# A change to a kernel

A Trainium2 kernel in Tile for eight cores. Each change is traced through the code before it is run; then its result is given, and at the end why.

## The inputs

From the reference program:

~~~python
kernel_name = 'mk_seq_postln_d1_jaxref_r4_db6922'
~~~

The reference program's inputs, by name, type and shape, before any split over the cores:

~~~text
L0_attn_x: bfloat16 [4, 1024, 256]
L0_attn_W_DQ: bfloat16 [256, 64]
L0_attn_W_UQ: bfloat16 [64, 256]
L0_attn_W_QR: bfloat16 [64, 128]
L0_attn_W_DKV: bfloat16 [256, 64]
L0_attn_W_UK: bfloat16 [64, 256]
L0_attn_W_UV: bfloat16 [64, 256]
L0_attn_W_KR: bfloat16 [256, 8]
L0_attn_W_O: bfloat16 [256, 256]
L0_ffn_Wg: bfloat16 [256, 8]
L0_ffn_W1: bfloat16 [8, 256, 512]
L0_ffn_b1: bfloat16 [8, 512]
L0_ffn_W2: bfloat16 [8, 512, 256]
L0_ffn_b2: bfloat16 [8, 256]
~~~

## The kernel

This version passes the check below. Lines that stand in the diff are not repeated here, as marked.

~~~python
import math
import ml_dtypes
import numpy as np
from concourse import bass, mybir
BF = mybir.dt.bfloat16
# ... lines 6 to 61 stand in the diff
        tc.psum_pool(name="psS", bufs=2) as psS,
# ... lines 63 to 380 stand in the diff
                    ev[:], ob[:].rearrange("p a b -> p (a b)"), remote_sem=rv, repeat="R p f -> S p R f"
# ... lines 382 to 401 stand in the diff
~~~

## The check

Each version is built for the chip and then run in the instruction-level simulator with its race detector on. The run must end, and the outputs must be finite and agree with the reference within bounds. A version can fail by a data race, a semaphore race, a deadlock, NaN or inf, wrong values, a read of memory that it has not written, or a refusal by the build. The simulator fills memory that was never written with NaN and refuses most reads of bytes that still belong to an earlier tile. Tile gives a tile its slot at its first write; tiles of one tag take their slots in the order in which the code first writes them, while other ready work may be reordered; a deadlock over slots is found when the kernel is built.

## Change 1, to the kernel above

~~~diff
--- before.py
+++ after.py
@@ -6,56 +6,45 @@
 F32 = mybir.dt.float32
 ACTF = mybir.ActivationFunctionType
 ALU = mybir.AluOpType
-AX = mybir.AxisListType
 S, D, H, E, F = 1024, 256, 16, 8, 512
 NQ = S // 2
 EPS = 1e-5
 CSC = 1.0 / math.sqrt(24.0)
 def input_shard_spec():
     return {"L0_attn_x": (("core_a", "core_b"), None, None)}
-def _consts():
+def _tables():
     bf = ml_dtypes.bfloat16
-    ident = np.eye(128)
-    place = np.zeros((128, 4, 128))
-    for h in range(H):
-        for d in range(8):
-            place[h * 8 + d, h // 4, 32 * (h % 4) + 16 + d] = 1.0
-    sel = np.zeros((128, 8, 128))
-    for e in range(E):
-        sel[e, e, :] = 1.0
-    krp = np.zeros((128, 128))
-    for j in range(4):
-        for d in range(8):
-            krp[64 + d, 32 * j + 16 + d] = 1.0
-    cst = np.concatenate([ident, place.reshape(128, -1), sel.reshape(128, -1), krp], 1)
-    inv = 10000.0 ** (-np.arange(0, 8, 2) / 8.0)
+    inv = np.repeat(10000.0 ** (-np.arange(0, 8, 2) / 8.0), 2)
     p = np.arange(128)[:, None]
     i = np.arange(64)[None, :]
-    par_dep = []
+    tabs = []
     for par in range(2):
-        tok = 2 * np.arange(NQ) + par
-        ang = tok[None, :] * np.repeat(inv, 2)[:, None]
-        cq = np.tile(np.cos(ang), (16, 1))
-        sq = np.tile(np.sin(ang), (16, 1))
         m = np.where(p < 64, i >= p, (i >= p - 64) if par else (i > p - 64)).astype(float)
-        kb, hf, il = np.meshgrid(np.arange(8), np.arange(2), np.arange(64), indexing="ij")
-        ktok = (2 * (64 * kb + il) + np.where(hf == 0, par, 1 - par)).reshape(-1)
-        kang = ktok[None, :] * np.repeat(inv, 2)[:, None]
-        kc = np.zeros((128, S))
-        ks = np.zeros((128, S))
-        kc[64:72] = np.cos(kang)
-        ks[64:72] = np.sin(kang)
-        par_dep.append(np.concatenate([cq, sq, m, kc, ks], 1))
-    return cst.astype(bf), np.stack(par_dep).astype(bf)
+        cols = [m]
+        for c in range(4):
+            il = np.arange(64)
+            tok = []
+            for r in range(2):
+                kb = 2 * c + r
+                tok += [2 * (64 * kb + il) + par, 2 * (64 * kb + il) + 1 - par]
+            tok = np.concatenate(tok)
+            co, si = np.ones((4, 32, 256)), np.zeros((4, 32, 256))
+            co[:, 16:24] = np.cos(tok[None] * inv[:, None])
+            si[:, 16:24] = np.sin(tok[None] * inv[:, None])
+            cols += [co.reshape(128, 256), si.reshape(128, 256)]
+        tabs.append(np.concatenate(cols, 1))
+    return np.eye(128).astype(bf), np.stack(tabs).astype(bf)
 def kernel(tc, ins, outs):
     nc = tc.nc
     out = outs[0]
-    cst_np, par_np = _consts()
-    cst_d = nc.inline_tensor(cst_np, name="kcst")
-    par_d = nc.inline_tensor(par_np, name="kpar")
+    id_np, tab_np = _tables()
+    id_d = nc.inline_tensor(id_np, name="kident")
+    tab_d = nc.inline_tensor(tab_np, name="ktab")
     pid = nc.sync.partition_id()
     par = pid % 2
     x = ins["L0_attn_x"]
+    ET = mybir.EngineType
+    V_, A_, G_, T_ = nc.vector, nc.scalar, nc.gpsimd, nc.tensor
     with (
         tc.sbuf_pool(name="w", bufs=1) as wp,
         tc.sbuf_pool(name="work", bufs=2) as kp,
@@ -63,318 +52,357 @@
         tc.psum_pool(name="psO", bufs=1) as psO,
         tc.psum_pool(name="psM", bufs=2) as psM,
         tc.psum_pool(name="psY", bufs=1) as psY,
+        tc.manual_schedule(engines={ET.PE, ET.Activation, ET.DVE, ET.Pool, ET.SP}),
     ):
-        xo = wp.tile([128, 4, D], BF, name="xo")
-        xh = wp.tile([128, 4, D], BF, name="xh")
+        def W(shape, name, dt=BF):
+            return wp.tile(shape, dt, name=name)
+        xo, xh = W([128, 4, D], "xo"), W([128, 4, D], "xh")
         xv = x[0, :, :].rearrange("(t p two) d -> two p t d", two=2, p=128)
-        nc.sync.dma_start(out=xo[:], in_=xv[bass.ds(par, 1), :, :, :])
-        nc.sync.dma_start(out=xh[:], in_=xv[bass.ds(1 - par, 1), :, :, :])
-        cst = wp.tile([128, cst_np.shape[1]], BF, name="cst")
-        nc.scalar.dma_start(out=cst[:], in_=cst_d[:, :])
-        ident = cst[:, 0:128]
-        wdq = wp.tile([128, 2, 64], BF, name="wdq")
-        nc.scalar.dma_start(out=wdq[:], in_=ins["L0_attn_W_DQ"][:, :].rearrange("(k p) n -> p k n", p=128))
-        wkv = wp.tile([128, 2, 128], BF, name="wkv")
-        nc.gpsimd.memset(wkv[:], 0.0)
-        wkr = wp.tile([128, 2, 8], BF, name="wkr")
-        wdkv = wp.tile([128, 2, 64], BF, name="wdkv")
-        nc.scalar.dma_start(out=wdkv[:], in_=ins["L0_attn_W_DKV"][:, :].rearrange("(k p) n -> p k n", p=128))
-        nc.scalar.dma_start(out=wkr[:], in_=ins["L0_attn_W_KR"][:, :].rearrange("(k p) n -> p k n", p=128))
-        wuq = wp.tile([64, 256], BF, name="wuq")
-        wqr = wp.tile([64, 128], BF, name="wqr")
-        wuk = wp.tile([64, 256], BF, name="wuk")
-        wuv = wp.tile([64, 256], BF, name="wuv")
-        nc.gpsimd.dma_start(out=wuq[:], in_=ins["L0_attn_W_UQ"][:, :])
-        nc.gpsimd.dma_start(out=wqr[:], in_=ins["L0_attn_W_QR"][:, :])
-        nc.gpsimd.dma_start(out=wuk[:], in_=ins["L0_attn_W_UK"][:, :])
-        nc.gpsimd.dma_start(out=wuv[:], in_=ins["L0_attn_W_UV"][:, :])
-        pt = wp.tile([128, par_np.shape[2]], BF, name="pt")
-        nc.sync.dma_start(out=pt[:], in_=par_d[bass.ds(par, 1), :, :])
-        cosq, sinq = pt[:, 0:512], pt[:, 512:1024]
-        mask = pt[:, 1024:1088]
-        cosk, sink = pt[:, 1088 : 1088 + S], pt[:, 1088 + S : 1088 + 2 * S]
-        wo = wp.tile([128, 2, D], BF, name="wo")
+        tab = W([128, tab_np.shape[2]], "tab")
+        mask = tab[:, 0:64]
+        def ld_x(a, b):
+            nc.sync.dma_start(out=xo[:, a:b], in_=xv[bass.ds(par, 1), :, a:b, :])
+            nc.sync.dma_start(out=xh[:, a:b], in_=xv[bass.ds(1 - par, 1), :, a:b, :])
+        ld_x(0, 1)
+        nc.sync.dma_start(out=tab[:, 0:576], in_=tab_d[bass.ds(par, 1), :, 0:576])
+        identt = W([128, 128], "identt")
+        ident = identt[:]
+        wc = W([128, 2, 128], "wc")
+        wkr = W([128, 2, 8], "wkr")
+        wuv = W([128, 256], "wuv")
+        wq = W([128, H, 32], "wq")
+        wqr = W([128, H, 32], "wqr")
+        wk = W([128, H, 32], "wk")
+        nc.scalar.dma_start(out=identt[:], in_=id_d[:, :])
+        nc.scalar.dma_start(out=wc[:, :, 0:64], in_=ins["L0_attn_W_DQ"][:, :].rearrange("(k p) n -> p k n", p=128))
+        nc.scalar.dma_start(out=wc[:, :, 64:128], in_=ins["L0_attn_W_DKV"][:, :].rearrange("(k p) n -> p k n", p=128))
+        nc.gpsimd.dma_start(out=wkr[:], in_=ins["L0_attn_W_KR"][:, :].rearrange("(k p) n -> p k n", p=128))
+        zt = W([128, 512], "zt")
+        V_.memset(zt[:], 0.0)
+        V_.memset(wq[:], 0.0)
+        V_.memset(wqr[:], 0.0)
+        G_.memset(wk[:], 0.0)
+        nc.gpsimd.dma_start(out=wq[0:64, :, 0:16], in_=ins["L0_attn_W_UQ"][:, :].rearrange("c (h d) -> c h d", d=16))
+        nc.gpsimd.dma_start(out=wq[0:64, :, 16:24], in_=ins["L0_attn_W_QR"][:, :].rearrange("c (h d) -> c h d", d=8))
+        nc.gpsimd.dma_start(out=wk[64:128, :, 0:16], in_=ins["L0_attn_W_UK"][:, :].rearrange("c (h d) -> c h d", d=16))
+        nc.scalar.dma_start(out=wuv[64:128, :], in_=ins["L0_attn_W_UV"][:, :])
+        QT = W([128, 4, 4, 4, 128], "QT")
+        V_.memset(QT[:, 0], 0.0)
+        wkp, wkpr = W([128, 2, 4, 32], "wkp"), W([128, 2, 4, 32], "wkpr")
+        V_.memset(wkp[:], 0.0)
+        V_.memset(wkpr[:], 0.0)
+        G_.memset(wuv[0:64, :], 0.0)
+        V = W([128, 8, H, 17], "V")
+        G_.memset(V[:, :, :, 16:17], 1.0)
+        Pd = [W([128, H, 128], "Pd%d" % i) for i in range(2)]
+        for i in range(2):
+            G_.memset(Pd[i][:, :, 0:64], 0.0)
+        wo = W([128, 2, D], "wo")
+        wg = W([128, 2, E], "wg")
+        b1r = W([32, 128], "b1r")
+        b2s = W([128, D], "b2s")
+        w1 = W([128, E, 2, F], "w1")
+        w2 = W([128, E, 4, D], "w2")
+        ld_x(1, 2)
+        nc.sync.dma_start(out=tab[:, 576:], in_=tab_d[bass.ds(par, 1), :, 576:])
+        ld_x(2, 4)
         nc.sync.dma_start(out=wo[:], in_=ins["L0_attn_W_O"][:, :].rearrange("(k p) n -> p k n", p=128))
-        wg = wp.tile([128, 2, E], BF, name="wg")
         nc.sync.dma_start(out=wg[:], in_=ins["L0_ffn_Wg"][:, :].rearrange("(k p) n -> p k n", p=128))
-        b1r = wp.tile([32, 128], BF, name="b1r")
         nc.sync.dma_start(out=b1r[:], in_=ins["L0_ffn_b1"][:, :].rearrange("e (t p) -> (e t) p", p=128))
-        b2s = wp.tile([8, D], BF, name="b2s")
-        nc.sync.dma_start(out=b2s[:], in_=ins["L0_ffn_b2"][:, :])
-        w1 = wp.tile([128, E, 2, F], BF, name="w1")
-        w2 = wp.tile([128, E, 4, D], BF, name="w2")
+        G_.memset(b2s[:], 0.0)
+        nc.sync.dma_start(out=b2s[0:8, :], in_=ins["L0_ffn_b2"][:, :])
         for e in range(0, E, 2):
             nc.sync.dma_start(out=w1[:, e : e + 2], in_=ins["L0_ffn_W1"][e : e + 2, :, :].rearrange("e (k p) f -> p e k f", p=128))
             nc.sync.dma_start(out=w2[:, e : e + 2], in_=ins["L0_ffn_W2"][e : e + 2, :, :].rearrange("e (k p) f -> p e k f", p=128))
+        iota8 = W([128, 8], "iota8", F32)
+        for e in range(E):
+            G_.memset(iota8[:, e : e + 1], float(e))
+        nhalf = W([128, 1], "nhalf", F32)
+        G_.memset(nhalf[:], -0.5)
+        pbp = [W([128, 128], "pbp%d" % t) for t in range(4)]
+        for t in range(4):
+            G_.memset(pbp[t][:], 0.0)
+        for t in range(1, 4):
+            G_.memset(QT[:, t], 0.0)
+        wu = psY.tile([128, 512], F32, tag="y", name="wu")
+        for _ in range(8):
+            T_.matmul(wu[:], zt[:, 0:128], zt[:], start=True, stop=True)
+        V_.tensor_scalar_mul(wqr[0:64, :, 16:24:2], wq[0:64, :, 17:24:2], -1.0)
+        V_.tensor_copy(wqr[0:64, :, 17:24:2], wq[0:64, :, 16:24:2])
         for k in range(2):
-            nc.gpsimd.tensor_copy(wkv[:, k, 0:64], wdkv[:, k, :])
-            nc.gpsimd.tensor_copy(wkv[:, k, 64:72], wkr[:, k, :])
-            nc.gpsimd.tensor_scalar_mul(wkv[:, k, 96:104:2], wkr[:, k, 1::2], -1.0)
-            nc.gpsimd.tensor_copy(wkv[:, k, 97:104:2], wkr[:, k, 0::2])
-        wqrr = wp.tile([64, 128], BF, name="wqrr")
-        nc.gpsimd.tensor_scalar_mul(wqrr[:, 0::2], wqr[:, 1::2], -1.0)
-        nc.gpsimd.tensor_copy(wqrr[:, 1::2], wqr[:, 0::2])
-        wqg = wp.tile([64, H, 32], BF, name="wqg")
-        nc.gpsimd.memset(wqg[:], 0.0)
-        nc.gpsimd.tensor_copy(wqg[:, :, 0:16], wuq[:].rearrange("c (h d) -> c h d", d=16))
-        wkg = wp.tile([72, 4, 128], BF, name="wkg")
-        nc.gpsimd.memset(wkg[:], 0.0)
-        wkgv = wkg[0:64].rearrange("c g (j d) -> c (g j) d", d=32)
-        nc.gpsimd.tensor_copy(wkgv[:, :, 0:16], wuk[:].rearrange("c (h d) -> c h d", d=16))
-        for g in range(4):
-            nc.gpsimd.tensor_copy(wkg[64:72, g, :], cst[64:72, 1664:1792])
-        xT = wp.tile([128, 2, 8, 2, 64], BF, name="xT")
-        for hf, src in ((0, xo), (1, xh)):
-            for k in range(2):
-                tp = psM.tile([128, 4, 128], BF, tag="h", name="tp")
-                for t in range(4):
-                    nc.tensor.transpose(tp[:, t, :], src[:, t, k * 128 : (k + 1) * 128], ident)
-                nc.vector.tensor_copy(xT[:, k, :, hf, :], tp[:].rearrange("p t (a i) -> p (t a) i", i=64))
-        cq_ps = psM.tile([64, 512], F32, tag="h", name="cq_ps")
-        for k in range(2):
-            nc.tensor.matmul(cq_ps[:], wdq[:, k, :], xT[:, k, :, 0, :], start=k == 0, stop=k == 1)
-        cq = wp.tile([64, 512], BF, name="cq")
-        nc.scalar.copy(cq[:], cq_ps[:])
-        ckv = wp.tile([72, S], BF, name="ckv")
-        for c in range(2):
-            kv_ps = psS.tile([128, 512], F32, tag="s", name="kv_ps")
-            for k in range(2):
-                nc.tensor.matmul(
-                    kv_ps[:], wkv[:, k, :], xT[:, k, 4 * c : 4 * c + 4].rearrange("p a b i -> p (a b i)"), start=k == 0, stop=k == 1
+            V_.tensor_copy(wkp[:, k, :, 16:24], wkr[:, k].unsqueeze(1).to_broadcast([128, 4, 8]))
+            V_.tensor_scalar_mul(wkpr[:, k, :, 16:24:2], wkr[:, k, 1::2].unsqueeze(1).to_broadcast([128, 4, 4]), -1.0)
+            V_.tensor_copy(wkpr[:, k, :, 17:24:2], wkr[:, k, 0::2].unsqueeze(1).to_broadcast([128, 4, 4]))
+        KT = W([128, 4, S], "KT")
+        def chunk(c):
+            d = {}
+            tb = tab[:, 64 + 512 * c : 64 + 512 * c + 512]
+            cosk, sink = tb[:, 0:256], tb[:, 256:512]
+            cosq = cosk.rearrange("p (r h i) -> p r h i", r=2, h=2)[:, :, 0]
+            sinq = sink.rearrange("p (r h i) -> p r h i", r=2, h=2)[:, :, 0]
+            def a():
+                tp = psM.tile([128, 2, 2, 128], BF, tag="h", name="tp")
+                for hf, src in ((0, xo), (1, xh)):
+                    for k in range(2):
+                        T_.transpose(tp[:, k, hf, :], src[:, c, k * 128 : (k + 1) * 128], ident)
+                xT = kp.tile([128, 2, 2, 2, 64], BF, tag="xT", name="xT")
+                if c == 0:
+                    V_.tensor_copy(xT[:, 0].rearrange("p r h i -> p h r i"), tp[:, 0].rearrange("p h (r i) -> p h r i", i=64))
+                    A_.copy(xT[:, 1].rearrange("p r h i -> p h r i"), tp[:, 1].rearrange("p h (r i) -> p h r i", i=64))
+                else:
+                    for k in range(2):
+                        V_.tensor_copy(xT[:, k].rearrange("p r h i -> p h r i"), tp[:, k].rearrange("p h (r i) -> p h r i", i=64))
+                d["xT"] = xT
+            def b():
+                xf = [d["xT"][:, k].rearrange("p r h i -> p (r h i)") for k in range(2)]
+                cp = psM.tile([128, 256], F32, tag="h", name="cp")
+                for k in range(2):
+                    T_.matmul(cp[:], wc[:, k, :], xf[k], start=k == 0, stop=k == 1)
+                cs = kp.tile([128, 256], BF, tag="cs", name="cs")
+                (A_.copy if c == 0 else V_.tensor_copy)(cs[:], cp[:])
+                rp = psM.tile([128, 2, 256], F32, tag="h", name="rp")
+                for i, w in enumerate((wkp, wkpr)):
+                    for k in range(2):
+                        T_.matmul(rp[:, i, :], w[:, k].rearrange("p a b -> p (a b)"), xf[k], start=k == 0, stop=k == 1)
+                r1 = kp.tile([128, 2, 256], BF, tag="r1", name="r1")
+                V_.tensor_mul(r1[:], rp[:], tb.rearrange("p (a b) -> p a b", a=2))
+                R = kp.tile([128, 256], BF, tag="R", name="R")
+                V_.tensor_add(R[:], r1[:, 0], r1[:, 1])
+                d["cs"], d["R"] = cs, R
+            def q():
+                own = d["cs"][:].rearrange("p (r h i) -> p r h i", r=2, h=2)[:, :, 0, :]
+                qs = []
+                for nm, w, tbl in (("qa", wq, cosq), ("qb", wqr, sinq)):
+                    ps = psM.tile([128, 4, 2, 64], F32, tag="h", name=nm)
+                    for g in range(4):
+                        T_.matmul(ps[:, g], w[:, 4 * g : 4 * g + 4, :].rearrange("c h d -> c (h d)"), own, start=True, stop=True)
+                    sb = kp.tile([128, 4, 2, 64], BF, tag=nm, name=nm + "s")
+                    V_.tensor_mul(sb[:], ps[:], tbl.unsqueeze(1).to_broadcast([128, 4, 2, 64]))
+                    qs.append(sb)
+                d["q"] = qs
+            def q2():
+                for j in range(4):
+                    r = slice(32 * j, 32 * j + 32)
+                    V_.tensor_add(
+                        QT[r, c, :, j, :],
+                        d["q"][0][r].rearrange("p g a b -> p g (a b)"),
+                        d["q"][1][r].rearrange("p g a b -> p g (a b)"),
+                    )
+            def k(gp):
+                def f():
+                    ps = psM.tile([128, 2, 256], F32, tag="h", name="kps")
+                    for i in range(2):
+                        g = 2 * gp + i
+                        T_.matmul(
+                            ps[:, i], wk[:, 4 * g : 4 * g + 4, :].rearrange("c h d -> c (h d)"), d["cs"][:], start=True, stop=True
+                        )
+                    V_.tensor_add(
+                        KT[:, 2 * gp : 2 * gp + 2, 256 * c : 256 * c + 256], ps[:], d["R"][:].unsqueeze(1).to_broadcast([128, 2, 256])
+                    )
+                return f
+            def v():
+                ps = psM.tile([128, 2, 256], F32, tag="h", name="vps")
+                for r in range(2):
+                    T_.matmul(ps[:, r], d["cs"][:, 128 * r : 128 * r + 128], wuv[:], start=True, stop=True)
+                (A_.copy if c == 0 else V_.tensor_copy)(
+                    V[:, 2 * c : 2 * c + 2, :, 0:16], ps[:].rearrange("p r (h d) -> p r h d", d=16)
                 )
-            sl = slice(512 * c, 512 * c + 512)
-            nc.scalar.copy(ckv[0:64, sl], kv_ps[0:64, :])
-            t1 = kp.tile([72, 512], F32, tag="kr1", name="t1")
-            t2 = kp.tile([72, 512], F32, tag="kr2", name="t2")
-            nc.vector.tensor_mul(t1[64:72], kv_ps[64:72, :], cosk[64:72, sl])
-            nc.vector.tensor_mul(t2[64:72], kv_ps[96:104, :], sink[64:72, sl])
-            nc.vector.tensor_add(ckv[64:72, sl], t1[64:72], t2[64:72])
-        qa = psM.tile([128, 512], F32, tag="h", name="qa")
-        qb = psM.tile([128, 512], F32, tag="h", name="qb")
-        nc.tensor.matmul(qa[:], wqr[:], cq[:], start=True, stop=True)
-        nc.tensor.matmul(qb[:], wqrr[:], cq[:], start=True, stop=True)
-        q1 = kp.tile([128, 512], BF, tag="q1", name="q1")
-        q2 = kp.tile([128, 512], BF, tag="q2", name="q2")
-        qr = wp.tile([128, 512], BF, name="qr")
-        nc.vector.tensor_mul(q1[:], qa[:], cosq)
-        nc.vector.tensor_mul(q2[:], qb[:], sinq)
-        nc.vector.tensor_add(qr[:], q1[:], q2[:])
-        QT = wp.tile([128, 4, 512], BF, name="QT")
-        KT = wp.tile([128, 4, S], BF, name="KT")
-        V = wp.tile([128, 8, H, 32], BF, name="V")
-        nc.gpsimd.memset(V[:], 1.0)
-        def proj_v(kb):
-            v_ps = psM.tile([128, 256], F32, tag="h", name="v_ps")
-            nc.tensor.matmul(v_ps[:], ckv[0:64, 128 * kb : 128 * kb + 128], wuv[:], start=True, stop=True)
-            nc.vector.tensor_copy(V[:, kb, :, 0:16], v_ps[:].rearrange("p (h d) -> p h d", d=16))
-        def proj_q(g):
-            q_ps = psM.tile([128, 512], F32, tag="h", name="q_ps")
-            nc.tensor.matmul(q_ps[:], wqg[:, 4 * g : 4 * g + 4, :].rearrange("c h d -> c (h d)"), cq[:], start=True, stop=False)
-            nc.tensor.matmul(q_ps[:], cst[:, 128 + 128 * g : 256 + 128 * g], qr[:], start=False, stop=True)
-            nc.vector.tensor_copy(QT[:, g, :], q_ps[:])
-        def proj_k(g, c):
-            k_ps = psM.tile([128, 512], F32, tag="h", name="k_ps")
-            nc.tensor.matmul(k_ps[:], wkg[:, g, :], ckv[:, 512 * c : 512 * c + 512], start=True, stop=True)
-            nc.vector.tensor_copy(KT[:, g, 512 * c : 512 * c + 512], k_ps[:])
-        for kb in range(4):
-            proj_v(kb)
-        for g in range(4):
-            proj_q(g)
-            proj_k(g, 0)
-        b1t_ps = psM.tile([128, 32], BF, tag="h", name="b1t_ps")
-        nc.tensor.transpose(b1t_ps[:], b1r[:], cst[0:32, 0:32])
-        nb1 = wp.tile([128, 32], F32, name="nb1")
-        nc.vector.tensor_scalar_mul(nb1[:], b1t_ps[:], -1.0)
-        b1t = wp.tile([128, 32], BF, name="b1t")
-        nc.vector.tensor_copy(b1t[:], b1t_ps[:])
-        iota8 = wp.tile([128, 8], F32, name="iota8")
-        for e in range(E):
-            nc.gpsimd.memset(iota8[:, e : e + 1], float(e))
-        nhalf = wp.tile([128, 1], F32, name="nhalf")
-        nc.gpsimd.memset(nhalf[:], -0.5)
-        def attention(q0):
-            nf = q0 // 64
-            segs = [(kb, 0, 256) for kb in range(nf)] + [(nf + r, 64 * r, 256 - 64 * r) for r in range(4)]
-            pairs = [(segs[i], segs[i + 1]) for i in range(0, len(segs), 2)]
-            osb = kp.tile([128, 4, 256], BF, tag="osb", name="osb")
-            for gp in range(2):
-                o_ps = psO.tile([128, 2, 256], F32, tag="o", name="o_ps")
-                for gi in range(2):
-                    g = 2 * gp + gi
-                    for hp in range(2):
-                        for s0, s1 in pairs:
-                            s_ps = psS.tile([128, 2, 512], F32, tag="s", name="s_ps")
-                            P = kp.tile([128, 2, 512], BF, tag="P", bufs=6, name="P")
-                            off = 0
-                            for kb, qo, n in (s0, s1):
-                                for j in range(2):
-                                    r = 32 * (2 * hp + j)
-                                    nc.tensor.matmul(
-                                        s_ps[:, j, off : off + n],
-                                        KT[r : r + 32, g, 128 * kb : 128 * kb + 128],
-                                        QT[r : r + 32, g, q0 + qo : q0 + qo + n],
-                                        start=True,
-                                        stop=True,
-                                    )
-                                off += n
-                            nc.scalar.activation(P[:, :, 0:off], s_ps[:, :, 0:off], ACTF.Exp, scale=CSC)
-                            if s0[0] >= nf:
-                                n0 = s0[2]
-                                for j in range(2):
-                                    seg = P[:, j, 0 : 2 * n0].rearrange("p (a n) -> p a n", n=n0)[:, :, 0:64]
-                                    nc.gpsimd.tensor_mul(seg, seg, mask.unsqueeze(1).to_broadcast([128, 2, 64]))
-                            off = 0
-                            for kb, qo, n in (s0, s1):
-                                for j in range(2):
-                                    h = 4 * g + 2 * hp + j
-                                    r = 32 * (2 * hp + j)
-                                    nc.tensor.matmul(
-                                        o_ps[r : r + 32, gi, qo : qo + n],
-                                        V[:, kb, h, :],
-                                        P[:, j, off : off + n],
-                                        start=kb == 0,
-                                        stop=kb == segs[-1][0],
-                                        skip_group_check=True,
-                                    )
-                                off += n
-                nc.vector.tensor_copy(osb[:, 2 * gp : 2 * gp + 2, :], o_ps[:])
-            return osb
-        def rstd_of(var, nm):
-            ve = kp.tile([128, 1], F32, tag="ve", name="ve")
-            nc.vector.tensor_scalar_add(ve[:], var, EPS)
-            rs = kp.tile([128, 1], F32, tag="rs", name="rs")
-            nc.gpsimd.tensor_tensor(rs[:], ve[:], nhalf[:], ALU.pow)
-            return rs
-        def norm(dst, src):
-            st = kp.tile([128, 6], F32, tag="st", name="st")
-            nc.vector.bn_stats(st[:], src)
-            mv = kp.tile([128, 2], F32, tag="mv", name="mv")
-            nc.vector.bn_aggr(mv[:], st[:])
-            rs = rstd_of(mv[:, 1:2], "r")
-            nc.vector.tensor_scalar(dst, src, mv[:, 0:1], rs[:], ALU.subtract, ALU.mult)
-        x1 = wp.tile([128, 4, D], BF, name="x1")
-        x1T = wp.tile([128, 2, 512], BF, name="x1T")
-        pT = wp.tile([8, 512], BF, name="pT")
-        pbc = wp.tile([128, 8, 512], BF, name="pbc")
-        def post(q0, osb):
-            for tt in range(2):
-                t = q0 // 128 + tt
-                ts = slice(128 * tt, 128 * tt + 128)
-                ot = psM.tile([128, 4, 4, 32], BF, tag="h", name="ot")
-                for g in range(4):
-                    nc.tensor.transpose(ot[:, g].rearrange("p a b -> p (a b)"), osb[:, g, ts], ident)
-                rd = kp.tile([128, 4, 4, 1], F32, tag="rd", name="rd")
-                nc.vector.reciprocal(rd[:], ot[:, :, :, 16:17])
-                at = kp.tile([128, 4, 4, 16], BF, tag="at", name="at")
-                nc.vector.tensor_mul(at[:], ot[:, :, :, 0:16], rd[:].to_broadcast([128, 4, 4, 16]))
-                aT_ps = psM.tile([128, 2, 128], BF, tag="h", name="aT_ps")
-                atf = at[:].rearrange("p a b d -> p (a b d)")
+            return [a, b, q, q2, k(0), k(1), v]
+        b1t = W([128, 32], "b1t", F32)
+        def prep_b1():
+            b1p = psM.tile([128, 32], BF, tag="h", name="b1p")
+            T_.transpose(b1p[:], b1r[:], identt[0:32, 0:32])
+            V_.tensor_copy(b1t[:], b1p[:])
+        ost = {}
+        def attention(t):
+            steps = []
+            n_all = 16 * (2 * t + 2)
+            cnt = [0]
+            def pv(P, blocks):
+                def f():
+                    if cnt[0] == 0:
+                        ost[t] = psO.tile([128, H, 17], F32, tag="o", name="o_ps")
+                    o = ost[t]
+                    for kb, h, ap in blocks():
+                        T_.matmul(
+                            o[:, h, :], ap, V[:, kb, h, :], start=cnt[0] == 0, stop=cnt[0] == n_all - 1, skip_group_check=True
+                        )
+                        cnt[0] += 1
+                return f
+            def diag2():
+                kb = 2 * t + 1
+                P = Pd[t % 2]
+                def qk():
+                    s = psS.tile([128, 2, 2, 4, 64], F32, tag="s", name="s_ps")
+                    for g in range(4):
+                        T_.matmul(s[:, g // 2, g % 2], KT[:, g, 128 * kb : 128 * kb + 128], QT[:, t, g, :, 64:128], start=True, stop=True)
+                    A_.activation(P[:, :, 64:128], s[:].rearrange("p a b c d -> p (a b c) d"), ACTF.Exp, scale=CSC)
+                    for hh, eng in ((0, V_ if t == 0 else G_), (1, V_)):
+                        seg = P[:, 8 * hh : 8 * hh + 8, 64:128]
+                        eng.tensor_mul(seg, seg, mask.unsqueeze(1).to_broadcast([128, 8, 64]))
+                return qk, pv(P, lambda: [(kb, h, P[:, h, :]) for h in range(H)])
+            def full(kb, gp):
+                P = kp.tile([128, 2, 4, 128], BF, tag="P", bufs=8, name="P")
+                def qk():
+                    s = psS.tile([128, 2, 4, 128], F32, tag="s", name="s_ps")
+                    for i in range(2):
+                        T_.matmul(s[:, i], KT[:, 2 * gp + i, 128 * kb : 128 * kb + 128], QT[:, t, 2 * gp + i], start=True, stop=True)
+                    A_.activation(P[:], s[:], ACTF.Exp, scale=CSC)
+                    if kb == 2 * t:
+                        seg = P[:].rearrange("p a b c -> p (a b) c")[:, :, 0:64]
+                        eng = V_ if t == 0 else G_
+                        eng.tensor_mul(seg, seg, mask.unsqueeze(1).to_broadcast([128, 8, 64]))
+                return qk, pv(P, lambda: [(kb, 8 * gp + i, P[:, i // 4, i % 4, :]) for i in range(8)])
+            def mk(fn, *a):
+                box = {}
+                def qk():
+                    box["s"] = fn(*a)
+                    box["s"][0]()
+                return qk, lambda: box["s"][1]()
+            if t == 0:
+                steps = [mk(full, 0, 0), mk(full, 0, 1), mk(diag2)]
+            else:
+                steps = [mk(diag2), mk(full, 2 * t, 0), mk(full, 2 * t, 1)]
+            steps += [mk(full, kb, gp) for kb in range(2 * t) for gp in range(2)]
+            return steps
+        def norm2(dsts, srcs):
+            mvs = []
+            for src in srcs:
+                st = kp.tile([128, 6], F32, tag="st", name="st")
+                V_.bn_stats(st[:], src)
+                mv = kp.tile([128, 2], F32, tag="mv", name="mv")
+                V_.bn_aggr(mv[:], st[:])
+                ve = kp.tile([128, 1], F32, tag="ve", name="ve")
+                V_.tensor_scalar_add(ve[:], mv[:, 1:2], EPS)
+                rs = kp.tile([128, 1], F32, tag="rs", name="rs")
+                G_.tensor_tensor(rs[:], ve[:], nhalf[:], ALU.pow)
+                mvs.append((mv, rs))
+            for dst, src, (mv, rs) in zip(dsts, srcs, mvs):
+                V_.tensor_scalar(dst, src, mv[:, 0:1], rs[:], ALU.subtract, ALU.mult)
+        x1 = W([128, 4, D], "x1")
+        x1T = W([128, 2, 512], "x1T")
+        pb = W([128, 4, 8], "pb", F32)
+        acc = W([128, 4, D], "acc", F32)
+        def post(t):
+            d = {}
+            def s1():
+                o = ost[t]
+                rd = kp.tile([128, H, 1], F32, tag="rd", name="rd")
+                V_.reciprocal(rd[:], o[:, :, 16:17])
+                at = kp.tile([128, H, 16], BF, tag="at", name="at")
+                V_.tensor_mul(at[:], o[:, :, 0:16], rd[:].to_broadcast([128, H, 16]))
+                d["at"] = at
+            def s2():
+                ap = psM.tile([128, 2, 128], BF, tag="h", name="aT_ps")
+                atf = d["at"][:].rearrange("p h d -> p (h d)")
                 for k in range(2):
-                    nc.tensor.transpose(aT_ps[:, k, :], atf[:, 128 * k : 128 * k + 128], ident)
+                    T_.transpose(ap[:, k, :], atf[:, 128 * k : 128 * k + 128], ident)
                 aT = kp.tile([128, 2, 128], BF, tag="aT", name="aT")
-                nc.vector.tensor_copy(aT[:], aT_ps[:])
+                V_.tensor_copy(aT[:], ap[:])
+                d["aT"] = aT
+            def s3():
                 w_ps = psM.tile([128, 256], F32, tag="h", name="w_ps")
                 for k in range(2):
-                    nc.tensor.matmul(w_ps[:], aT[:, k, :], wo[:, k, :], start=k == 0, stop=k == 1)
+                    T_.matmul(w_ps[:], d["aT"][:, k, :], wo[:, k, :], start=k == 0, stop=k == 1)
                 xp = kp.tile([128, 256], F32, tag="xp", name="xp")
-                nc.vector.tensor_add(xp[:], w_ps[:], xo[:, t, :])
-                norm(x1[:, t, :], xp[:])
-                xt_ps = psM.tile([128, 2, 128], BF, tag="h", name="xt_ps")
+                V_.tensor_add(xp[:], w_ps[:], xo[:, t, :])
+                norm2([x1[:, t, :]], [xp[:]])
+            def s4():
+                xt = psM.tile([128, 2, 128], BF, tag="h", name="xt_ps")
                 for k in range(2):
-                    nc.tensor.transpose(xt_ps[:, k, :], x1[:, t, 128 * k : 128 * k + 128], ident)
-                gs = slice(128 * t, 128 * t + 128)
-                nc.vector.tensor_copy(x1T[:, :, gs], xt_ps[:])
+                    T_.transpose(xt[:, k, :], x1[:, t, 128 * k : 128 * k + 128], ident)
+                V_.tensor_copy(x1T[:, :, 128 * t : 128 * t + 128], xt[:])
+            def s5():
                 l_ps = psM.tile([128, 8], F32, tag="h", name="l_ps")
                 for k in range(2):
-                    nc.tensor.matmul(l_ps[:], x1T[:, k, gs], wg[:, k, :], start=k == 0, stop=k == 1)
-                lg = kp.tile([128, 8], F32, tag="lg", name="lg")
-                nc.vector.tensor_copy(lg[:], l_ps[:])
-                mx = kp.tile([128, 8], F32, tag="mx", name="mx")
-                nc.vector.max(mx[:], lg[:])
-                ix = kp.tile([128, 8], mybir.dt.uint32, tag="ix", name="ix")
-                nc.vector.max_index(ix[:], mx[:], lg[:])
-                ixf = kp.tile([128, 8], F32, tag="ixf", name="ixf")
-                nc.vector.tensor_copy(ixf[:], ix[:])
-                nm = kp.tile([128, 1], F32, tag="nm", name="nm")
-                nc.vector.tensor_scalar_mul(nm[:], mx[:, 0:1], -1.0)
-                ex = kp.tile([128, 8], F32, tag="ex", name="ex")
-                sm = kp.tile([128, 1], F32, tag="sm", name="sm")
-                nc.scalar.activation(ex[:], lg[:], ACTF.Exp, bias=nm[:], accum_out=sm[:])
-                rsm = kp.tile([128, 1], F32, tag="rsm", name="rsm")
-                nc.vector.reciprocal(rsm[:], sm[:])
-                exn = kp.tile([128, 8], F32, tag="exn", name="exn")
-                nc.vector.tensor_scalar_mul(exn[:], ex[:], rsm[:])
-                m1 = kp.tile([128, 8], F32, tag="m1", name="m1")
-                nc.vector.scalar_tensor_tensor(m1[:], iota8[:], ixf[:, 0:1], exn[:], ALU.is_equal, ALU.mult)
-                m2 = kp.tile([128, 8], F32, tag="m2", name="m2")
-                nc.vector.scalar_tensor_tensor(m2[:], iota8[:], ixf[:, 1:2], exn[:], ALU.is_equal, ALU.mult)
-                pb = kp.tile([128, 8], BF, tag="pb", name="pb")
-                nc.vector.tensor_add(pb[:], m1[:], m2[:])
-                pt_ps = psM.tile([8, 128], BF, tag="h", name="pt_ps")
-                nc.tensor.transpose(pt_ps[:], pb[:], ident)
-                nc.vector.tensor_copy(pT[:, gs], pt_ps[:])
-            for e in range(0, E, 2):
-                b_ps = psM.tile([128, 2, 256], F32, tag="h", name="b_ps")
-                for k in range(2):
-                    nc.tensor.matmul(
-                        b_ps[:, k, :], cst[0:8, 640 + 128 * (e + k) : 768 + 128 * (e + k)], pT[:, q0 : q0 + 256], start=True, stop=True
-                    )
-                nc.vector.tensor_copy(pbc[:, e : e + 2, q0 : q0 + 256], b_ps[:])
-        def make_c():
-            crow = wp.tile([128, 2, 256], BF, name="crow")
-            for a in range(2):
-                c_ps = psM.tile([128, 256], F32, tag="h", name="c_ps")
-                for j in range(4):
-                    e = 4 * a + j
-                    for k in range(4):
-                        nc.tensor.matmul(
-                            c_ps[32 * j : 32 * j + 1, :], b1t[:, 4 * e + k : 4 * e + k + 1], w2[:, e, k, :], start=k == 0, stop=k == 3
-                        )
-                for j in range(4):
-                    nc.vector.tensor_copy(crow[32 * j : 32 * j + 1, a, :], c_ps[32 * j : 32 * j + 1, :])
-            c8 = wp.tile([8, 256], BF, name="c8")
-            for a in range(2):
-                for j in range(4):
-                    nc.sync.dma_start(out=c8[4 * a + j : 4 * a + j + 1, :], in_=crow[32 * j : 32 * j + 1, a, :])
-            return c8
-        def moe(q0, c8):
-            y_ps = psY.tile([128, 2, 256], F32, tag="y", name="y_ps")
-            first = True
-            for tt in range(2):
-                ps = slice(q0 + 128 * tt, q0 + 128 * tt + 128)
-                nc.tensor.matmul(y_ps[:, tt, :], pT[:, ps], b2s[:], start=first, stop=False, skip_group_check=True)
-                first = False
-                nc.tensor.matmul(y_ps[:, tt, :], pT[:, ps], c8[:], start=False, stop=False, skip_group_check=True)
+                    T_.matmul(l_ps[:], x1T[:, k, 128 * t : 128 * t + 128], wg[:, k, :], start=k == 0, stop=k == 1)
+                def sm(shape, nm, dt=F32):
+                    return kp.tile(shape, dt, tag=nm, name=nm)
+                lg, mx, ix, ixf = sm([128, 8], "lg"), sm([128, 8], "mx"), sm([128, 8], "ix", mybir.dt.uint32), sm([128, 8], "ixf")
+                V_.tensor_copy(lg[:], l_ps[:])
+                V_.max(mx[:], lg[:])
+                nm = sm([128, 1], "nm")
+                V_.tensor_scalar_mul(nm[:], mx[:, 0:1], -1.0)
+                ex, su, rs = sm([128, 8], "ex"), sm([128, 1], "su"), sm([128, 1], "rsu")
+                A_.activation(ex[:], lg[:], ACTF.Exp, bias=nm[:], accum_out=su[:])
+                V_.max_index(ix[:], mx[:], lg[:])
+                V_.tensor_copy(ixf[:], ix[:])
+                m1 = sm([128, 8], "m1")
+                V_.tensor_scalar(m1[:], iota8[:], ixf[:, 0:1], None, ALU.is_equal)
+                V_.scalar_tensor_tensor(m1[:], iota8[:], ixf[:, 1:2], m1[:], ALU.is_equal, ALU.add)
+                V_.reciprocal(rs[:], su[:])
+                V_.scalar_tensor_tensor(pb[:, t, :], ex[:], rs[:], m1[:], ALU.mult, ALU.mult)
+                V_.tensor_copy(pbp[t][:, 0:8], pb[:, t, :])
+            def s6():
+                pt = psM.tile([128, 128], BF, tag="h", name="pt_ps")
+                T_.transpose(pt[:], pbp[t][:], ident)
+                pT = kp.tile([128, 128], BF, tag="pT", name="pT")
+                V_.tensor_copy(pT[:], pt[:])
+                d["pT"] = pT
+            def s7():
+                b_ps = psM.tile([128, 256], F32, tag="h", name="b_ps")
+                T_.matmul(b_ps[:], d["pT"][:], b2s[:], start=True, stop=True)
+                V_.tensor_add(acc[:, t, :], b_ps[:], x1[:, t, :])
+            return [s1, s2, s3, s4, s5, s6, s7]
+        def moe(tiles, pattern):
+            q0, n = 128 * tiles[0], 128 * len(tiles)
+            nt = len(tiles)
+            fpb = 512 // n
+            d = {}
+            def w1s(e, f0):
+                def fn():
+                    if f0 == 0:
+                        d["hs", e] = kp.tile([128, 4, n], BF, tag="hs%d" % n, bufs=3, name="hs")
+                    h_ps = psM.tile([128, fpb, n], F32, tag="h", name="h_ps")
+                    for i in range(fpb):
+                        for k in range(2):
+                            T_.matmul(
+                                h_ps[:, i],
+                                w1[:, e, k, 128 * (f0 + i) : 128 * (f0 + i) + 128],
+                                x1T[:, k, q0 : q0 + n],
+                                start=k == 0,
+                                stop=k == 1,
+                            )
+                    for i in range(fpb):
+                        f = f0 + i
+                        bias = b1t[:, 4 * e + f : 4 * e + f + 1]
+                        if pattern[f]:
+                            A_.activation(d["hs", e][:, f], h_ps[:, i], ACTF.Relu, bias=bias)
+                        else:
+                            V_.tensor_scalar(d["hs", e][:, f], h_ps[:, i], bias, 0.0, ALU.add, ALU.max)
+                return fn
+            def w2s(e, i):
+                def fn():
+                    if nt == 2:
+                        if i == 0:
+                            d["y", e] = psY.tile([128, 2, 256], F32, tag="y", name="y_ps")
+                        y = d["y", e][:, i, :]
+                    else:
+                        if e % 2 == 0:
+                            d["y", e] = d["y", e + 1] = psY.tile([128, 2, 256], F32, tag="y", name="y_ps")
+                        y = d["y", e][:, e % 2, :]
+                    t = tiles[i]
+                    for f in range(4):
+                        T_.matmul(y, d["hs", e][:, f, 128 * i : 128 * i + 128], w2[:, e, f, :], start=f == 0, stop=f == 3)
+                    V_.scalar_tensor_tensor(acc[:, t, :], y, pb[:, t, e : e + 1], acc[:, t, :], ALU.mult, ALU.add)
+                return fn
+            def fin():
+                ob = wp.tile([128, nt, 256], BF, name="ob%d" % q0)
+                norm2([ob[:, i, :] for i in range(nt)], [acc[:, t, :] for t in tiles])
+                return ob
+            f1 = lambda e: [w1s(e, f0) for f0 in range(0, 4, fpb)]
+            f2 = lambda e: [w2s(e, i) for i in range(nt)]
+            seq = f1(0)
             for e in range(E):
-                hs = kp.tile([128, 4, 256], BF, tag="hs", bufs=3, name="hs")
-                for f in range(4):
-                    h_ps = psM.tile([128, 256], F32, tag="h", name="h_ps")
-                    for k in range(2):
-                        nc.tensor.matmul(
-                            h_ps[:], w1[:, e, k, 128 * f : 128 * f + 128], x1T[:, k, q0 : q0 + 256], start=k == 0, stop=k == 1
-                        )
-                    nc.vector.scalar_tensor_tensor(
-                        hs[:, f, :], h_ps[:], nb1[:, 4 * e + f : 4 * e + f + 1], pbc[:, e, q0 : q0 + 256], ALU.max, ALU.mult
-                    )
-                for tt in range(2):
-                    for f in range(4):
-                        nc.tensor.matmul(
-                            y_ps[:, tt, :],
-                            hs[:, f, 128 * tt : 128 * tt + 128],
-                            w2[:, e, f, :],
-                            start=False,
-                            stop=(e == E - 1 and f == 3),
-                            skip_group_check=True,
-                        )
-            ob = kp.tile([128, 2, 256], BF, tag="ob", name="ob")
-            for tt in range(2):
-                t = q0 // 128 + tt
-                z = kp.tile([128, 256], F32, tag="z", name="z")
-                nc.vector.tensor_add(z[:], y_ps[:, tt, :], x1[:, t, :])
-                norm(ob[:, tt, :], z[:])
-            return ob
-        def send(hf, ob):
-            ev = wp.tile([128, 8, 512], BF, name="ev%d" % hf)
+                a = f1(e + 1) if e + 1 < E else []
+                b = f2(e)
+                for i in range(max(len(a), len(b))):
+                    seq += a[i : i + 1] + b[i : i + 1]
+            return seq, fin
+        def send(tiles, ob):
+            nt = len(tiles)
+            n = nt * 256
+            ev = wp.tile([128, 8, n], BF, name="ev%d" % tiles[0])
             with tc.collective(replica_groups=[list(range(8))], shared_outs=[ev[:]], sems=1) as cc:
                 (rv,) = cc.sems
                 inc = cc.remote_dma_broadcast_einops(
@@ -382,20 +410,65 @@
                 )
                 cc.wait_inc(rv, inc, acquire=[ev[:]])
             for b in range(4):
-                o = out[b, :, :].rearrange("(hf t p two) d -> hf p two t d", hf=2, t=2, p=128, two=2)
+                o = out[b, :, :].rearrange("(t p two) d -> p two t d", t=4, p=128, two=2)
                 eng = nc.sync if b % 2 == 0 else nc.scalar
                 for two in range(2):
-                    eng.dma_start(out=o[hf, :, two, :, :], in_=ev[:, 2 * b + two, :].rearrange("p (t d) -> p t d", d=256))
-        oA = attention(0)
-        post(0, oA)
-        for kb in range(4, 8):
-            proj_v(kb)
-        for g in range(4):
-            proj_k(g, 1)
-        oB = attention(256)
-        c8 = make_c()
-        obA = moe(0, c8)
-        send(0, obA)
-        post(256, oB)
-        obB = moe(256, c8)
-        send(1, obB)
+                    eng.dma_start(
+                        out=o[:, two, tiles[0] : tiles[0] + nt, :], in_=ev[:, 2 * b + two, :].rearrange("p (t d) -> p t d", d=256)
+                    )
+        LAG = 3
+        c0 = chunk(0)
+        for f in c0:
+            f()
+        steps = []
+        for t in range(4):
+            steps += attention(t)
+        fill = {}
+        def put(start, gap, fs):
+            for i, f in enumerate(fs):
+                fill.setdefault(int(start + gap * i), []).append(f)
+        put(0, 0.4, chunk(1))
+        put(3, 0.8, chunk(2))
+        put(9, 1, chunk(3))
+        put(8, 1, [prep_b1])
+        put(2 + LAG, 1.0, post(0))
+        put(9 + LAG, 1.0, post(1))
+        mA, fA = moe([0, 1], (1, 1, 1, 1))
+        put(16, 0.34, mA)
+        put(20 + LAG, 1.0, post(2))
+        m2, f2 = moe([2], (1, 1, 1, 0))
+        tail = []
+        put(28, 0.7, m2)
+        last = len(steps) + LAG
+        for i in range(len(steps) + LAG):
+            if i < len(steps):
+                steps[i][0]()
+            for f in fill.get(i, []):
+                f()
+            if i >= LAG:
+                steps[i - LAG][1]()
+        rest = [f for i in sorted(fill) if i >= last for f in fill[i]]
+        p3 = post(3)
+        k = 2
+        for f in p3[:4]:
+            f()
+            for _ in range(k):
+                if rest:
+                    rest.pop(0)()
+        for f in rest:
+            f()
+        m3, f3 = moe([3], (1, 0, 1, 0))
+        for f in m3[:3]:
+            f()
+        for i, f in enumerate(p3[4:]):
+            f()
+        obA = fA()
+        ob2 = f2()
+        send([0, 1], obA)
+        for f in m3[3:8]:
+            f()
+        send([2], ob2)
+        for f in m3[8:]:
+            f()
+        ob3 = f3()
+        send([3], ob3)
~~~

### Trace

1. Hunks in order.
   - Tables: `_tables` replaces `_consts`. `ktab` is [2,128,2112], a 64-column mask plus 4×512 columns of cos/sin.
   - Pools: adds `tc.manual_schedule` over PE, ACT, DVE, Pool and SP.
   - Loads: new tiles `identt, wc, wkr, wuv, wq, wqr, wk, wkp, wkpr, QT, V, Pd, b2s, pbp, acc, pb`.
   - `chunk(c)`: psM tag "h"; writes `KT`, `QT`, `V`.
   - `attention(t)`: psS "s", psO "o", P with 8 slots, `Pd`.
   - `post(t)`: stages s1 to s7; writes `x1`, `x1T`, `pb`, `pbp` and `acc`.
   - `moe`: psY "y", `hs256`/`hs128`; updates `acc` in place.
   - `send`: three sends, by tiles.
   - Driver: `LAG`, `fill`, `put`, and the loop that fixes the order.

2. Does PSUM fit? The widest "s" tile is 1024 fp32 = 4096 bytes, 2 banks; two slots take 4. "o" is 16·17·4 = 1088 bytes, 1 bank. "h" is at most 2048 bytes, two slots, 2 banks. "y" takes 1. The total is 8 of 8. It fits.

3. Is every byte of the projection operands written? `wq`, `wqr` and `wk` are memset whole and then filled by DMA. `wuv` gets rows 64:128 by DMA and 0:64 by `G_.memset(wuv[0:64, :], 0.0)`. `wkp`/`wkpr` are memset, then columns 16:24 are filled. `V[..., 16:17]` is memset to 1.0 and `V[..., 0:16]` comes from `v()`. `Pd[:, :, 0:64]` is zeroed and 64:128 comes from Exp. `b2s` is zeroed, then rows 0:8 are loaded. All closed by these lines.

4. Are the numbers of a chunk right? For c=0, own token p = 64r+i is 2(64·kb+i)+par with kb = 2c+r, the order of `tok`. `xT` is (r h i), matching 256 columns. `QT[r, c, :, j, :]` fills rows 32j..32j+31 only for head j, so a 128-row contraction with `KT` isolates one head. RoPE rows 16:24 meet cos and sin; elsewhere cos is 1 and sin is 0. This holds.

5. Do two engines meet in one bank? In `a()` at c=0 VectorE reads `tp[:, 0]` and ScalarE `tp[:, 1]`, one 1 KiB tile. The Trainium skill's PSUM page says that two reads by two engines in one bank collide too. They are in one tensor, however, and Tile serializes same-bank pairs within a tensor. Closed; the mixed `pattern` in `w1s` closes the same way.

6. Accumulation in "o": `start=cnt[0] == 0` clears the bank's bits once; later heads find clear bits and overwrite, then add. The count is 16(2t+2): t=0 runs 8+8+16 = 32. The product lands on all 128 partitions, so no quadrant is left out. Good.

7. Step numbers. t=0 has steps 0–2, t=1 has 3+4 = 7 (3–9), t=2 has 11 (10–20), t=3 has 15 (21–35); 36 in all. `chunk(1)` ends at fill 2, before step 3; `chunk(2)` at int(3+4.8)=7, before step 10; `chunk(3)` at 15, before step 21. `KT` and `QT` are written in time.

8. Does `post(0)` read a finished `o`? The loop runs `steps[i][0]()`, then `for f in fill.get(i, [])`, then `steps[i - LAG][1]()`. With LAG = 3, `put(2 + LAG, 1.0, post(0))` puts s1 at i=5. Step 2's PV is also at i=5, but last in the iteration. So s1 reads `o` before 16 matmuls for kb=1 are added. Tile takes dependences from trace order, so the read comes first. All heads already hold kb=0, so the values are finite, but queries 64–127 of tile 0 lose their diagonal block. Likewise t=1 reads at i=12, before step 9's PV, and t=2 at i=23, before step 20's. That makes a value fault on every schedule.

9. Is `acc` written before `moe` adds to it? Writer: s7, `V_.tensor_add(acc[:, t, :], b_ps[:], x1[:, t, :])`. For t=1, `put(9 + LAG, 1.0, post(1))` starts at 12, so s7 falls at 18. Reader: `V_.scalar_tensor_tensor(acc[:, t, :], y, pb[:, t, e : e + 1], acc[:, t, :], ...)`. `mA` has n=256, fpb=2; the sequence is w1s(0,0), w1s(0,2), w1s(1,0), w2s(0,0), w1s(1,2), w2s(0,1). Entry 5, w2s(0,1), lands at int(16+0.34·5) = int(17.7) = 17. It reads `acc[:, 1, :]` one iteration before its first write at 18.

10. Could another line fill `acc[:, 1, :]` first? `acc` has no memset; its only writers are s7 and `w2s`. At i=17 only `acc[:, 0, :]` has been written (s7 of post(0) at 11). The engines are under a manual schedule and both instructions are VectorE in trace order; even with reordering, a read traced before a write stays before it. The pool is `w`, in which `acc` is the only tile of its name, so the bytes are fresh and hold the simulator's NaN fill. The result is NaN in `acc[:, 1, :]`; s7 at 18 then overwrites it, also dropping expert 0's share for tile 1.

11. Remaining uses: `pb[:, 1]` comes from s5 at 16, before 17. `x1T` of tile 1 comes from s4 at 15, before 16. `m2` at 28 has its first w2s at int(29.4)=29, and s7 of post(2) at 29 was put earlier in that list, so it is in order. `b1t` is at 8. `m3[:3]` reaches w2s(0,0) for tile 3 before `p3[4:]` runs s5 and s7: it reads `pb[:, 3]` and `acc[:, 3]` unwritten as well, a second instance of the same fault.

12. Slots: P, `hs256`, `hs128` and "y" are released in trace order; at most one `moe` uses "y" at a time, as `mA` ends at int(26.54)=26, before 28. "o" of t=1 is first written at i=6, after s1. No cycle shows.

13. Weighing: steps 9 and 11 are certain reads of NaN-filled `acc` (and `pb`) during the run, met before any comparison of outputs. Step 8's wrong values would show only at the end. The forecast is NaN on the way. The same event could be named as a read of unwritten memory; if no check stops it mid-run, wrong values follow.

Verdict before the run: it produces NaN or inf (chance of passing: 4 in 100).

### Result

The version read memory that it had not written, or went out of bounds.

~~~text
concourse.bass_interp.WorkerFailure: Worker process crashed during simulation: 1 (exit code 1), 2 (exit code 1), 3 (exit code 1), 4 (exit code 1), 5 (exit code 1), 6 (exit code 1), 7 (exit code 1), 8 (exit code 1)
Worker 1 raised RuntimeError: Attempt to read data for sbuf tensor acc_223 (id: 40) accessed memory that's uninitialized
(The other workers' errors are in this exception's `raised`, and on stderr.)
~~~

## Trying a fix

Step 9 found it: `acc_223` is `acc`, whose slice for tile 1 is read at 17 by w2s(0,1) and first written at 18 by s7. `mA` must start at 17. The same slip in `m3[:3]` (step 11) and the early read of `o` (step 8) need mending too.

~~~diff
--- before.py
+++ after.py
@@ -435,5 +435,5 @@
         put(9 + LAG, 1.0, post(1))
         mA, fA = moe([0, 1], (1, 1, 1, 1))
-        put(16, 0.34, mA)
+        put(17, 0.34, mA)
         put(20 + LAG, 1.0, post(2))
         m2, f2 = moe([2], (1, 1, 1, 0))
@@ -444,8 +444,8 @@
             if i < len(steps):
                 steps[i][0]()
+            if i >= LAG:
+                steps[i - LAG][1]()
             for f in fill.get(i, []):
                 f()
-            if i >= LAG:
-                steps[i - LAG][1]()
         rest = [f for i in sorted(fill) if i >= last for f in fill[i]]
         p3 = post(3)
@@ -459,5 +459,5 @@
             f()
         m3, f3 = moe([3], (1, 0, 1, 0))
-        for f in m3[:3]:
+        for f in m3[:2]:
             f()
         for i, f in enumerate(p3[4:]):
@@ -466,5 +466,5 @@
         ob2 = f2()
         send([0, 1], obA)
-        for f in m3[3:8]:
+        for f in m3[2:8]:
             f()
         send([2], ob2)
~~~

Entry 5 of `mA` moves to int(18.7) = 18, behind s7 in that list. Its last entry, 31, falls at 27, still before `m2` at 28. `m3[:2]` holds only w1s calls. Each s1 now follows its last PV and precedes the next tile's first. No slot or space count grows. The remaining risk is a fault in code that the simulator never reached, such as the three sends or the numeric bounds. Chance of passing: 77 in 100.

The patched version passed the check.

The passing run confirms the patched order in the simulator; it was not run on a chip. The patch cures the reads by order and keeps the rewrite. The three parts of the patch (the start of `mA`, the swap and the `m3` slices) were never tested alone. The swap moves the filler work from before the lagged PV to after it. "`mA` must start at 17" is too strong: 16.5 also puts entry 5 at 18.

## Why change 1 failed

The deciding rule comes from the check: a VectorE read of memory never written, as here of `acc`, is refused. That the read precedes the write follows from the code's order, in which Tile records dependences.

Before the change the experts' sum was gathered in PSUM, not in SBUF: `y_ps` began with a `start=first` matmul, and `z` was written whole from `y_ps` and `x1`.

A chip would be harmed, by the code (not run): stale `acc` is summed, then s7 overwrites it, so expert 0's share of tiles 1 and 3 is lost.

The trace in hindsight. The forecast named the wrong kind of failure, though its cause is the real one. Step 9 decided it, and its numbers are correct.

Step 10, "The result is NaN in `acc[:, 1, :]`", is false: the simulator refused the read, so no value was produced. Step 13, "The forecast is NaN on the way", fails for the same reason; its aside that the event "could be named as a read of unwritten memory" is what happened.

Step 8 named a second fault, which holds by the code's order, but no run compared its values with the reference. In the patched version s1 still falls at 5, 12 and 23, now behind the PV of the same iteration. The fault of step 11 in `m3` is also absent there.

Step 3 is wrong about `wqr`: no DMA fills it. After the memset, `V_.tensor_scalar_mul` and `V_.tensor_copy` write its columns 16:24, in rows 0:64, from `wq`. Its conclusion that every byte is written still holds. Step 1 lists `wkr` among the new tiles, but a tile of that name and shape stood there before the change.

To carry over. When work is placed by hand at fractional iteration numbers, compute the iteration of each accumulator's first write and of each in-place update, for every tile and for the tail after the loop. Where an in-place VectorE update like this one falls on an earlier iteration than the first write, or earlier within the same iteration, it reads unwritten memory, which this simulator refuses outright.
